# A change to a kernel

A Trainium2 kernel in raw Bass. Each change is traced through the code before it is run; then its result is given, and at the end why.

## The inputs

The reference program's inputs, by name, type and shape:

~~~text
x: float32 [2, 256, 48, 48]
L0_conv_ln_g: float32 [256]
L0_conv_ln_b: float32 [256]
L0_conv_skip_scale: float32 [1]
L0_conv_proj_W: float32 [256, 256]
L0_conv_proj_b: float32 [256]
L0_conv_in_W: float32 [64, 128]
L0_conv_conv_W: float32 [128, 1, 3, 3]
L0_conv_conv_b: float32 [128]
L0_conv_x_proj_W: float32 [4, 36, 128]
L0_conv_dt_W: float32 [4, 128, 4]
L0_conv_dt_b: float32 [4, 128]
L0_conv_A_logs: float32 [512, 16]
L0_conv_Ds: float32 [512]
L0_conv_onorm_g: float32 [128]
L0_conv_onorm_b: float32 [128]
L0_conv_out_W: float32 [128, 64]
L1_ffn_gate_w: float32 [256, 8]
L1_ffn_gate_b: float32 [8]
L1_ffn_W1: float32 [8, 256, 512]
L1_ffn_b1: float32 [8, 512]
L1_ffn_W2: float32 [8, 512, 256]
L1_ffn_b2: float32 [8, 256]
~~~

## The kernel

This version passes the check below. Parts that the changes do not touch are left out, as marked.

~~~python
import math
from contextlib import ExitStack
import concourse.bass as bass
from concourse import mybir
F32 = mybir.dt.float32
BF16 = mybir.dt.bfloat16
F32R = mybir.dt.float32r
U32 = mybir.dt.uint32
I32 = mybir.dt.int32
ALU = mybir.AluOpType
ACT = mybir.ActivationFunctionType
AX = mybir.AxisListType
B, C, H, W = 2, 256, 48, 48
L = H * W
NT = B * L
BR = 4
U = B * BR
DM = C // BR
D = 128
K = 4
R, N = 4, 16
WC = 768
NCH = L // WC
# ... lines 24 to 29 stand in the diff
NB = WC // 128
FLIP, HEAT = 10, 2
TT = 384
NTT = NT // TT
TPI = L // TT
KB = NT // 128
E, HF = 8, 512
HB = HF // 128
TILES = 2 * NT // 128 + E - 1
FAR = 8192
BROWS = 40
ROUND = 12582912.0
class Space:
    def __init__(self, nc, ctx, tag):
        self.nc, self.ctx, self.tag = nc, ctx, tag
    def sb(self, name, shape, dt=F32):
        return self.ctx.enter_context(self.nc.sbuf_tensor(f"{self.tag}_{name}", shape, dt))
    def ps(self, name, shape, dt=F32):
        return self.ctx.enter_context(self.nc.psum_tensor(f"{self.tag}_{name}", shape, dt))
    def sem(self, name):
        return self.nc.alloc_semaphore(f"{self.tag}_{name}")
def products(pe, out, highs, lows, start, stop):
    (wh, xh), (wl, xl) = highs, lows
    pe.matmul(out, wl, xh, start=start, stop=False)
    pe.matmul(out, wh, xl, start=False, stop=False)
    return pe.matmul(out, wh, xh, start=False, stop=stop)
# ... lines 56 to 64 stand in the diff
        a_log = s.sb("a_log", [D, K, N])
        a_exp = s.sb("a_exp", [D, K, N])
# ... lines 67 to 83 stand in the diff
        loads.append((keep["out_W"][:, :], w["out_W"]))
        loads.append((keep["ln_g"][:, :], w["ln_g"].rearrange("(h p) -> p h", h=2)))
        loads.append((keep["ln_b"][:, :], w["ln_b"].rearrange("(h p) -> p h", h=2)))
        loads.append((keep["proj_b"][:, :], w["proj_b"].rearrange("(h p) -> p h", h=2)))
        loads.append((keep["proj_W"][:, :, :], w["proj_W"].rearrange("(h p) n -> p h n", h=2)))
        loads.append((keep["skip"][:, :], w["skip_scale"].partition_broadcast(64)))
        loads.append((a_log[:, :, :], w["A_logs"].rearrange("(k d) n -> d k n", k=K)))
        n_loads = len(loads)
        block = ctx.enter_context(nc.Block())
        @block.sync
# ... lines 94 to 101 stand in the diff
            pool.memset(keep["ones"][:, :], 1.0).then_inc(pool_set, 1)
            pool.memset(keep["eps"][:, :], 1e-5).then_inc(pool_set, 1)
            pool.memset(keep["ln_2_20"][:, :], 20 * math.log(2.0))
            pool.memset(sel_f32[:, :, :], 0.0).then_inc(ones_set, 1)
            pool.wait_ge(ones_set, 2)
            pool.affine_select(out=keep["ident"][:, :], in_=keep["ident"][:, :], compare_op=ALU.not_equal,
                               fill=1.0, base=0, pattern=[[-1, 128]], channel_multiplier=1).then_inc(ident_set, 1)
            for part in range(2):
                pool.wait_ge(ident_set, part + 1)
                v = sel_f32[:, :, :]
                pool.affine_select(out=v, in_=v, compare_op=ALU.not_equal, fill=1.0, base=-N * part,
                                   pattern=[[-1, N], [0, 128]], channel_multiplier=1).then_inc(ident_set, 1)
            pool.wait_ge(ident_set, 3)
            pool.tensor_copy(keep["b_sel"][:, :, :], sel_f32[:, :, :])
# ... lines 116 to 150 stand in the diff
        s = Space(nc, ctx, tag)
        x = s.sb("x", [128, LN, 2, TT])
        xc = s.sb("xc", [128, LN, 2, TT])
        sq = s.sb("sq", [128, LN, 2, TT])
        sd = s.sb("sd", [128, LN, TT])
        rs = s.sb("rs", [128, LN, TT])
        ps_m = s.ps("ps_m", [128, LN, 512])
# ... lines 158 to 166 left out
        def _(sp):
            for ln in range(LN):
                sp.sem_inc(link[ln], 1)
                sp.sem_inc(gone[ln], 16)
            with sp.Fori(0, B) as b:
                with sp.Fori(0, TPI // LN) as i:
                    for ln in range(LN):
                        sp.wait_ge(link[ln], b * (STEP * TPI // LN) + i * STEP + 1)
                        sp.dma_start(x[:, ln, :, :], sv[b, i * LN + ln]).then_inc(came[ln], 16)
                    for ln in range(LN):
                        sp.wait_ge(link[ln], b * (STEP * TPI // LN) + i * STEP + STEP + 1)
# ... lines 178 to 194 left out
        def _(dve):
            with dve.Fori(0, NTT // LN) as i:
                for ln in range(LN):
                    dve.wait_ge(link[ln], i * STEP + 2)
                    mean = ps_m[:, ln, 0:TT].unsqueeze(1).to_broadcast([128, 2, TT])
                    dve.tensor_tensor(xc[:, ln, :, :], x[:, ln, :, :], mean, ALU.subtract).then_inc(link[ln], 1)
                for ln in range(LN):
                    dve.wait_ge(link[ln], i * STEP + 7)
                    inv = rs[:, ln, :].unsqueeze(1).to_broadcast([128, 2, TT])
                    dve.tensor_tensor(xc[:, ln, :, :], xc[:, ln, :, :], inv, ALU.mult).then_inc(link[ln], 1)
        @block.scalar
        def _(act):
            with act.Fori(0, NTT // LN) as i:
# ... lines 208 to 211 left out
                for ln in range(LN):
                    act.wait_ge(link[ln], i * STEP + 5)
                    act.activation(sd[:, ln, :], ps_v[:, ln, 0:TT], ACT.Ln, bias=keep["eps"][:, 0:1]).then_inc(link[ln], 1)
                for ln in range(LN):
                    act.wait_ge(link[ln], i * STEP + 6)
                    act.activation(rs[:, ln, :], sd[:, ln, :], ACT.Exp, scale=-0.5).then_inc(link[ln], 1)
                for ln in range(LN):
                    act.wait_ge(link[ln], i * STEP + 8)
                    for h in range(2):
                        last = act.activation(sq[:, ln, h, :], xc[:, ln, h, :], ACT.Identity,
                                              scale=keep["ln_g"][:, h:h + 1], bias=keep["ln_b"][:, h:h + 1])
                    last.then_inc(link[ln], 1)
def turned(x, at, size):
    return x.rearrange("p (w h) -> p h w", h=H)[:, at // W:(at + size) // W, :]
def like(x, view):
    return x if len(view.shape) == 2 else x.rearrange("p (a b) -> p a b", b=W)
# ... lines 228 to 455 stand in the diff
        ring = lambda name, n, shape=(128, WC), dt=F32: [s.sb(f"{name}{i}", list(shape), dt) for i in range(n)]
        CR, SR, PR, HR, DR, WR = 6, 2, 3, 6, 4, 2
        dd = ring("dd", 2, (128, 2, WC))
        cut = ring("cut", 2, dt=F32R)
        c_rep, b_rep = ring("c_rep", CR), ring("b_rep", SR)
        da, bu = ring("da", DR), ring("bu", SR)
        rows = ring("rows", 2, (N, WC))
        du_t = ring("du_t", 2, (128, WC + NB * N))
        warm = ring("warm", WR, (128, NB, 128))
        h, hc, y = ring("h", N), ring("hc", HR), ring("y", 2)
        ps_p = [s.ps(f"ps_p{i}", [128, 1024]) for i in range(PR)]
        ps_y = s.ps("ps_y", [128, 1024])
# ... lines 468 to 471 left out
        cut_clear, spread_done, ex_done, mult_done, bu_done, scan_done, hc_done, sum_done, y_taken = (
            s.sem(x) for x in ("cut_clear", "spread_done", "ex_done", "mult_done", "bu_done", "scan_done", "hc_done", "sum_done", "y_taken"))
# ... lines 474 to 490 left out
        def _(sp):
            def load_step(u, st, tile0):
# ... lines 493 to 495 left out
                sp.dma_start(dd[st % 2][:, :, :], P["dd"][u, k, cn]).then_inc(dd_here[st % 2], 16)
                sp.dma_start(cut[st % 2][0:2 * N, :].bitcast(F32), P["cut"][u, k, :, :, cn * WC:cn * WC + WC].rearrange("a n l -> (a n) l")).then_inc(dd_here[st % 2], 16)
# ... lines 498 to 508 left out
            def unit(u, first, last):
                for t in range(TILES):
                    st, n = divmod(t, N)
                    k, cn, _, _ = steps[st]
                    at = u * TILES + t
# ... lines 514 to 556 left out
        def _(pe):
# ... lines 558 to 582 left out
            def turn(u, t, first, last):
                slot_free(u, place(t), first, last)
                w = warm_at(t)
                pe.wait_ge(warm_done, u * NW + w + 1)
                for b in range(NB):
                    mm = pe.transpose(ps_p[place(t) % PR][:, b * 128:b * 128 + 128], warm[w % WR][:, b, :], keep["ident"][:, :])
                mm.then_inc(turned_done, 1)
# ... lines 590 to 623 left out
        def _(act):
# ... lines 625 to 634 left out
            def heat(u, t, first):
# ... lines 636 to 640 left out
                for b in range(NB):
                    at = WC + b * N + n
                    last = act.activation(warm[w % WR][:, b, :], du_t[st % 2][:, b * 128:b * 128 + 128], ACT.Identity,
                                          scale=du_t[st % 2][:, at:at + 1])
                last.then_inc(warm_done, 1)
            def unit(u, first, last):
                for t in range(TILES):
# ... lines 648 to 667 left out
                    if n in SOFT:
                        dst = ps_p[place(t) % PR][:, 0:WC]
# ... lines 670 to 676 left out
                    else:
                        dst = da[cool_at(t) % DR][:, :]
# ... lines 679 to 693 left out
        def _(dve):
# ... lines 695 to 701 left out
            def scan(u, t, first):
# ... lines 703 to 718 left out
                at = 0 if back else WC - 1
# ... lines 720 to 737 left out
        def _(pool):
            def drive(u, t, first):
                st, n = divmod(t, N)
                f = soft_at(t)
                pool.wait_ge(dd_here[st % 2], u * (48 * STEP // 2) + 48 * (st // 2) + 48)
                pool.wait_ge(b_here[f % SR], u * (16 * NS // SR) + 16 * (f // SR) + 16)
                if not (first and f < SR):
                    tile = next(x for x in range(-TILES, TILES) if x % N in SOFT and soft_at(x) == f - SR)
                    pool.wait_ge(scan_done, u * TILES + tile + 1 + 3)
                pool.tensor_tensor(bu[f % SR][:, :], dd[st % 2][:, 1, :], b_rep[f % SR][:, :], ALU.mult).then_inc(bu_done, 1)
# ... lines 748 to 770 left out
def merge_phase(nc, P, keep):
    LN = 6
    LAST = 13
    with ExitStack() as ctx:
# ... lines 775 to 777 left out
        xs = s.sb("xs", [128, 2, L])
# ... lines 779 to 817 left out
        def _(dve):
            with dve.Fori(0, U // 2) as i:
                for k in range(2):
                    dve.wait_ge(came[k], i * (16 * (K + 2)) + 16 * (K + 2))
                    for g in range(TL):
                        base = i * (2 * PU) + (k * PU + g * LAST + PU + 1)
                        for ln in range(LN):
                            at = (g * LN + ln) * TT
                            dve.wait_ge(link[ln], base)
                            dve.tensor_tensor(a[ln][:, :], y4[:, k, 0, at:at + TT], y4[:, k, 2, at:at + TT], ALU.add).then_inc(link[ln], 1)
                        for ln in range(LN):
                            at = (g * LN + ln) * TT
                            dve.wait_ge(link[ln], base + 1)
                            dve.scalar_tensor_tensor(yy[ln][:, :], xs[:, k, at:at + TT], keep["d_sum"][:, 0:1],
                                                     a[ln][:, :], ALU.mult, ALU.add).then_inc(link[ln], 1)
# ... lines 833 to 843 left out
                        for ln in range(LN):
                            at = (g * LN + ln) * TT
# ... lines 846 to 864 left out
        def _(act):
            with act.Fori(0, U // 2) as i:
                for k in range(2):
                    for g in range(TL):
# ... lines 869 to 878 left out
                        for ln in range(LN):
                            act.wait_ge(link[ln], base + 10)
                            act.activation(ya[ln][:, :], yy[ln][:, :], ACT.Identity, scale=keep["onorm_g"][:, 0:1],
                                           bias=keep["onorm_b"][:, 0:1]).then_inc(link[ln], 1)
# ... lines 883 to 902 left out
        at = lambda x, i, ln: x[:, :, bass.ds(i * (LN * TT) + ln * TT, TT)]
# ... lines 904 to 1003 left out
        hi_done, lo_done = s.sem("hi_done"), s.sem("lo_done")
# ... lines 1005 to 1072 left out
        ps_b = s.ps("ps_b", [128, LN, 512])
# ... lines 1074 to 1080 left out
        at = lambda x, i, ln: x[:, :, bass.ds(i * (LN * TT) + ln * TT, TT)]
# ... lines 1082 to 1180 left out
def gate_phase(nc, P, w, keep, xl, we):
    with ExitStack() as ctx:
        s = Space(nc, ctx, "gate")
        raw = [s.sb(f"raw{i}", [128, 2 * HF]) for i in range(2)]
        rows = s.sb("rows", [BROWS, HF + C])
        gw = s.sb("gw", [128, 2, E])
        gb = s.sb("gb", [128, E])
        xt = [s.sb(f"xt{i}", [128, 2, C]) for i in range(2)]
        small = lambda name, n=E, dt=F32: s.sb(name, [128, KB, n], dt)
        lg, top, dif = (small(n) for n in ("lg", "top", "dif"))
# ... lines 1191 to 1193 left out
        one = s.sb("one", [128, 2, KB, E])
# ... lines 1195 to 1199 left out
        ident = s.sb("ident", [128, 2, KB])
# ... lines 1201 to 1211 left out
        ps_c = s.ps("ps_c", [128, 2, 512])
        ps_r = s.ps("ps_r", [128, 2, 512])
        ps_i = s.ps("ps_i", [128, 512])
        loaded, gate_full, step_done, ex_done = s.sem("loaded"), s.sem("gate_full"), s.sem("step_done"), s.sem("ex_done")
# ... lines 1216 to 1231 left out
        def _(sp):
# ... lines 1233 to 1239 left out
            def weights(n):
                src, parts, _, _ = srcs[n]
# ... lines 1242 to 1253 left out
        def _(pool):
# ... lines 1255 to 1264 left out
            for n in range(2 * E):
                _, _, hi, lo = srcs[n]
# ... lines 1267 to 1296 left out
        def _(act):
            def cut(n):
                _, parts, hi, _ = srcs[n]
                act.wait_ge(raw_here[n % 2], 16 * (n // 2 + 1))
                act.activation(hi, raw[n % 2][:, :], ACT.Copy).then_inc(hi_cut, 1)
# ... lines 1302 to 1316 left out
        def _(dve):
            dve.wait_ge(rows_cut, 1)
            dve.tensor_tensor(we["rows"][32:32 + E, :], rows[32:32 + E, :], we["rows"][32:32 + E, :].bitcast(F32), ALU.subtract)
# ... lines 1320 to 1344 left out
            for c in range(2):
                at = iota[:, 0:KB]
# ... lines 1347 to 1377 left out
            for c in range(2):
                v = tot[:, :, c, :].rearrange("p e j -> p j e")
                last = dve.tensor_tensor(v, v, ps_r[:, c, 0:KB * E].rearrange("p (j e) -> p j e", e=E), ALU.add)
            last.then_inc(rank_done, 1)
            dve.wait_ge(rank_done, 9)
            for c in range(2):
                v = tot[:, :, c, :].rearrange("p e j -> p j e")
                last = dve.tensor_tensor(one[:, c, :, :], one[:, c, :, :], v, ALU.mult)
# ... lines 1386 to 1422 left out
            dve.tensor_copy(we["to"][:, :], ids[:, :])
def expert_phase(nc, P, keep, acc, we, out):
    with ExitStack() as ctx:
        s = Space(nc, ctx, "moe")
        ring = lambda name, n, shape, dt=F32: [s.sb(f"{name}{i}", shape, dt) for i in range(n)]
# ... lines 1428 to 1444 left out
        ov = out.rearrange("b (h p) y x -> b p h (y x)", h=2)
# ... lines 1446 to 1471 left out
        def _(sp):
# ... lines 1473 to 1476 left out
            def load(t):
                if t >= 2:
                    sp.wait_ge(both_done, BL * (t - 1))
                for c in range(2):
                    at = 1 + FAR * c + t * TT
# ... lines 1482 to 1579 left out
        def _(dve):
# ... lines 1581 to 1590 left out
            for i in range(TILES):
# ... lines 1592 to 1597 left out
                dve.tensor_tensor(v(h_lo[i % 2]), ps_t[i % 2][:, :], v(h_hi[i % 2]).bitcast(F32), ALU.subtract).then_inc(hl_done, 1)
            move_y(TILES - 1)
            def join(t):
                for a in range(BL):
                    dve.wait_ge(first_done, BL * t + a + 1)
                    v = yb[t % 2][:, 0, a, :]
                    dve.scalar_tensor_tensor(v, yb[t % 2][:, 1, a, :], we["v"][:, t * BL + a, 1:2], v, ALU.mult, ALU.add).then_inc(both_done, 1)
            def add(t):
                dve.wait_ge(acc_here, 16 * NTT)
                dve.wait_ge(back_done, t + 1)
                for h in range(2):
                    v = acc[:, h, t * TT:t * TT + TT]
                    last = dve.tensor_tensor(v, v, (ps_x if h == 0 else ps_h)[t % 2][:, 0:TT], ALU.add)
# ... lines 1611 to 1616 left out
def conv_attn_hybrid_kernel(nc, x, w0, w1, out):
    dram = lambda name, shape, dt=F32: nc.dram_tensor(name, shape, dt).ap()
    P = {
# ... lines 1620 to 1625 left out
        "z": dram("z_dram", (B, C, L)),
        "zn": dram("zn_dram", (B, C, L)),
        "x1": dram("x1_dram", (NTT, 128, 2, TT)),
        "x2": dram("x2_dram", (NTT, 128, 2, TT)),
        "xt": dram("xt_dram", (1 + NT, C)),
        "y2": dram("y2_dram", (2 * FAR + 1 + TILES * 128, C)),
    }
    with ExitStack() as ctx:
        s = Space(nc, ctx, "keep")
        shapes = {
            "ident": [128, 128], "ones_c": [128, 128], "ones": [128, 128], "eps": [128, 1], "ln_2_20": [128, 1],
            "ln_g": [128, 2], "ln_b": [128, 2], "proj_b": [128, 2], "proj_W": [128, 2, C],
# ... lines 1638 to 1645 stand in the diff
        with nc.cleanup_on_exit(), ExitStack() as mamba:
# ... lines 1647 to 1652 stand in the diff
            scan_phase(nc, P, keep)
            merge_phase(nc, P, keep)
        norm_phase(nc, "norm1", P["z"], P["zn"], keep)
        o_t = s.sb("o_t", [128, 2, NT])
        with ExitStack() as attn:
            f_hi, f_lo = (attn.enter_context(nc.sbuf_tensor(n, [128, 2, NT], F32R)) for n in ("f_hi", "f_lo"))
# ... lines 1659 to 1664 left out
        we["rows"], we["sel"] = s.sb("rows", [BROWS, HF + C], F32R), s.sb("sel", [BROWS, TILES])
# ... lines 1666 to 1686 left out
~~~

## The check

Each version is built for the chip and then run in the instruction-level simulator with its race detector on. The run must end, and the outputs must be finite and agree with the reference within bounds. A version can fail by a data race, a semaphore race, a deadlock, NaN or inf, wrong values, a read of memory that it has not written, or a refusal by the build. The simulator fills memory that was never written with NaN and refuses most reads of bytes that still belong to an earlier tile.

## Change 1, to the kernel above

~~~diff
--- before.py
+++ after.py
@@ -24,6 +24,8 @@
 HW_ = WC // 2
 STEPS = K * NCH
 PAIRS = 2
+STACK = 104
+PIECE = 512
 SOFT = (4, 12)
 WARM = (1, 3, 6, 8, 10, 13, 15)
 HARD = tuple(n for n in range(N) if n not in SOFT + WARM)
@@ -56,9 +58,8 @@
 def setup_phase(nc, P, w, keep):
     with ExitStack() as ctx:
         s = Space(nc, ctx, "setup")
-        dts_rows = s.sb("dts_rows", [R, K, D])
-        dtw_t = s.sb("dtw_t", [R, K, D])
-        bc_rows = s.sb("bc_rows", [2 * N, K, D])
+        dt_raw = s.sb("dt_raw", [STACK, K, D])
+        x_rows = s.sb("x_rows", [R + 2 * N, K, D])
         conv_taps = s.sb("conv_taps", [128, D, 9])
         in_w2 = s.sb("in_w2", [128, D])
         ds4 = s.sb("ds4", [D, K])
@@ -67,17 +68,19 @@
         sel_f32 = s.sb("sel_f32", [128, N, 128])
         ps_w = s.ps("ps_w", [128, 4, 512])
         loaded, ones_set, ident_set = s.sem("loaded"), s.sem("ones_set"), s.sem("ident_set")
-        weff_ps, bc_ps, exp_done, a_done = s.sem("weff_ps"), s.sem("bc_ps"), s.sem("exp_done"), s.sem("a_done")
-        pool_set, dve_done = s.sem("pool_set"), s.sem("dve_done")
+        bc_ps, exp_done, a_done = s.sem("bc_ps"), s.sem("exp_done"), s.sem("a_done")
+        pool_set, dt_clear, dt_here, dt_cut = s.sem("pool_set"), s.sem("dt_clear"), s.sem("dt_here"), s.sem("dt_cut")
         loads = []
-        loads.append((dts_rows[:, :, :], w["x_proj_W"][:, 0:R, :].rearrange("k c d -> c k d")))
-        loads.append((dtw_t[:, :, :], w["dt_W"].rearrange("k d r -> r k d")))
-        loads.append((bc_rows[:, :, :], w["x_proj_W"][:, R:, :].rearrange("k c d -> c k d")))
+        loads.append((x_rows[:, :, :], w["x_proj_W"].rearrange("k c d -> c k d")))
+        late = [(dt_raw[40:41, :, :], w["dt_b"].rearrange("(a k) d -> a k d", a=1))]
+        for r in range(2):
+            for at in (32, 96):
+                for k in (2 * r, 2 * r + 1):
+                    late.append((dt_raw[at + R * r:at + R * r + R, k, :], w["dt_W"][k].rearrange("d r -> r d")))
         for half in range(2):
             loads.append((in_w2[64 * half:64 * half + 64, :], w["in_W"]))
         loads.append((conv_taps[:, :, :], w["conv_W"].rearrange("d a y x -> (a d) (y x)").partition_broadcast(128)))
         loads.append((ds4[:, :], w["Ds"].rearrange("(k d) -> d k", k=K)))
-        loads.append((keep["dt_b"][:, :], w["dt_b"].rearrange("k d -> d k")))
         loads.append((keep["conv_b"][:, :], w["conv_b"].rearrange("(d a) -> d a", a=1)))
         loads.append((keep["onorm_g"][:, :], w["onorm_g"].rearrange("(d a) -> d a", a=1)))
         loads.append((keep["onorm_b"][:, :], w["onorm_b"].rearrange("(d a) -> d a", a=1)))
@@ -94,8 +97,13 @@
         def _(sp):
             for dst, src in loads:
                 sp.dma_start(dst, src, allow_slow_non_contiguous=True).then_inc(loaded, 16)
+            sp.wait_ge(dt_clear, 1)
+            for dst, src in late:
+                sp.dma_start(dst, src, allow_slow_non_contiguous=True).then_inc(dt_here, 16)
         @block.gpsimd
         def _(pool):
+            pool.memset(dt_raw[:, :, :], 0.0).then_inc(dt_clear, 1)
+            pool.memset(keep["w_bc"][:, :, :], 0.0).then_inc(pool_set, 1)
             pool.memset(keep["ident"][:, :], 0.0).then_inc(ones_set, 1)
             pool.memset(keep["ones_c"][:, :], 1.0 / C).then_inc(pool_set, 1)
             pool.memset(keep["ones_d"][:, :], 1.0 / D).then_inc(pool_set, 1)
@@ -116,35 +124,36 @@
         @block.tensor
         def _(pe):
             pe.wait_ge(loaded, 16 * n_loads)
+            pe.wait_ge(ident_set, 1)
             for k in range(K):
-                mm = pe.matmul(ps_w[:, k, 0:D], dts_rows[:, k, :], dtw_t[:, k, :], start=True, stop=True)
-            mm.then_inc(weff_ps, 1)
-            pe.wait_ge(ident_set, 1)
-            pe.wait_ge(dve_done, 1)
-            for k in range(K):
-                mm = pe.transpose(ps_w[:, k, 256:256 + 2 * N], bc_rows[:, k, :], keep["ident"][0:2 * N, 0:2 * N])
+                mm = pe.transpose(ps_w[:, k, 0:R + 2 * N], x_rows[:, k, :], keep["ident"][0:R + 2 * N, 0:R + 2 * N])
             mm.then_inc(bc_ps, 1)
         @block.scalar
         def _(act):
             act.wait_ge(loaded, 16 * n_loads)
             act.activation(a_exp[:, :, :], a_log[:, :, :], ACT.Exp).then_inc(exp_done, 1)
+            act.wait_ge(dt_here, 16 * len(late))
+            act.activation(keep["w_dt"][:, :, :], dt_raw[:, :, :], ACT.Copy).then_inc(dt_cut, 1)
         @block.vector
         def _(dve):
-            dve.wait_ge(weff_ps, 1)
-            dve.tensor_copy(keep["w_eff"][:, :, :], ps_w[:, :, 0:D]).then_inc(dve_done, 1)
             dve.wait_ge(exp_done, 1)
             dve.wait_ge(pool_set, 4)
+            dve.wait_ge(pool_set, 5)
             dve.tensor_scalar(keep["a_neg"][:, :, :], a_exp[:, :, :], -1.0, None, ALU.mult).then_inc(a_done, 1)
-            for dy in range(3):
+            for dx in range(3):
                 for half in range(2):
                     p = slice(64 * half, 64 * half + 64)
-                    dve.tensor_tensor(keep["w_pair"][p, dy, :], in_w2[p, :], conv_taps[p, :, 3 * dy + half], ALU.mult)
-                dve.tensor_tensor(keep["w_one"][:, dy, :], in_w2[0:64, :], conv_taps[0:64, :, 3 * dy + 2], ALU.mult)
+                    dve.tensor_tensor(keep["w_pair"][p, dx, :], in_w2[p, :], conv_taps[p, :, 3 * half + dx], ALU.mult)
+                dve.tensor_tensor(keep["w_one"][:, dx, :], in_w2[0:64, :], conv_taps[0:64, :, 6 + dx], ALU.mult)
             dve.tensor_reduce(keep["d_sum"][:, :], ds4[:, :], AX.X, ALU.add)
             dve.wait_ge(bc_ps, 1)
-            for r in range(2):
-                dve.tensor_copy(keep["w_bc"][:, :, :].rearrange("d p (b r n) -> d r p b n", b=2, r=2)[:, r],
-                                ps_w[:, 2 * r:2 * r + 2, 256:256 + 2 * N].rearrange("d p (b n) -> d p b n", b=2))
+            for p in range(PAIRS):
+                for k in range(2):
+                    d = p + 2 * k
+                    for to, at, n in ((N * k, R, N), (2 * N + R * k, 0, R), (4 * N + N * k, R + N, N)):
+                        dve.tensor_copy(keep["w_bc"][:, p, to:to + n], ps_w[:, d, at:at + n])
+            dve.wait_ge(dt_cut, 1)
+            dve.tensor_tensor(keep["w_dt_lo"][:, :, :], dt_raw[0:64, :, :], keep["w_dt"][0:64, :, :].bitcast(F32), ALU.subtract)
 def norm_phase(nc, tag, src, dst, keep):
     LN = 6
     with ExitStack() as ctx:
@@ -228,228 +237,271 @@
 def delta_phase(nc, P, keep):
     with ExitStack() as ctx:
         s = Space(nc, ctx, "delta")
-        pad = s.sb("pad", [128, 2, H + 2, W + 2])
-        xs = [s.sb(f"xs{i}", [128, L]) for i in range(2)]
+        img = [s.sb(f"img{i}", [128, L + 2 * W]) for i in range(2)]
+        xs = [s.sb(f"xs{i}", [128, L]) for i in range(3)]
         xt = [s.sb(f"xt{i}", [128, L]) for i in range(2)]
-        ring = lambda name: [s.sb(f"{name}{i}", [128, WC]) for i in range(3)]
-        mag, pos, lg, dm = ring("mag"), ring("pos"), ring("lg"), ring("dm")
-        dd = [s.sb(f"dd{i}", [128, 2, WC]) for i in range(3)]
-        bc = [s.sb(f"bc{i}", [4 * N, L]) for i in range(2)]
-        b_hi = [s.sb(f"b_hi{i}", [2 * N, L], F32R) for i in range(2)]
-        b_lo = [s.sb(f"b_lo{i}", [2 * N, L], F32R) for i in range(2)]
-        ps_a = [s.ps(f"ps_a{i}", [128, 2, 512]) for i in range(3)]
-        ps_b = s.ps("ps_b", [4 * N, 512])
-        ps_c = s.ps("ps_c", [128, 512])
-        cleared, x_done, xt_done = s.sem("cleared"), s.sem("x_done"), s.sem("xt_done")
-        img_here = [s.sem("img_here0"), s.sem("img_here1")]
-        xs_out = [s.sem("xs_out0"), s.sem("xs_out1")]
-        a_full, b_full, b_taken, c_full, c_taken = (s.sem(x) for x in ("a_full", "b_full", "b_taken", "c_full", "c_taken"))
-        mag_done, ex_done, lg_done, hi_done = (s.sem(x) for x in ("mag_done", "ex_done", "lg_done", "hi_done"))
-        dm_done, co_done, sm_done, delta_done = (s.sem(x) for x in ("dm_done", "co_done", "sm_done", "delta_done"))
-        du_done, lo_done = s.sem("du_done"), s.sem("lo_done")
-        dd_out = [s.sem(f"dd_out{i}") for i in range(3)]
+        bc = [s.sb(f"bc{i}", [6 * N, L]) for i in range(2)]
+        cut = [s.sb(f"cut{i}", [STACK, L], F32R) for i in range(2)]
+        mag = [s.sb(f"mag{i}", [128, PIECE]) for i in range(3)]
+        de = [s.sb(f"de{i}", [128, 2 * L]) for i in range(2)]
+        du = [s.sb(f"du{i}", [128, 2 * L]) for i in range(2)]
+        ps_a = [s.ps(f"ps_a{i}", [128, PIECE]) for i in range(3)]
+        ps_e = [s.ps(f"ps_e{i}", [128, PIECE]) for i in range(3)]
+        ps_b = s.ps("ps_b", [128, PIECE])
+        ps_c = s.ps("ps_c", [128, PIECE])
+        cleared, ones_set, xs_ready, xt_ready = s.sem("cleared"), s.sem("ones_set"), s.sem("xs_ready"), s.sem("xt_ready")
+        img_here = [s.sem(f"img_here{i}") for i in range(2)]
+        xs_out = [s.sem(f"xs_out{i}") for i in range(3)]
         bc_out = [s.sem(f"bc_out{i}") for i in range(2)]
+        dd_out = [s.sem(f"dd_out{i}") for i in range(2)]
+        a_full, b_full, c_full, c_taken = (s.sem(x) for x in ("a_full", "b_full", "c_full", "c_taken"))
+        even_taken, odd_taken, hi_done, lo_done = (s.sem(x) for x in ("even_taken", "odd_taken", "hi_done", "lo_done"))
+        mag_done, ex_done, dm_done, co_done, v_done = (s.sem(x) for x in ("mag_done", "ex_done", "dm_done", "co_done", "v_done"))
+        ln_done, de_done, du_done = (s.sem(x) for x in ("ln_done", "de_done", "du_done"))
         block = ctx.enter_context(nc.Block())
-        UP = U // 2
-        Q = STEPS
+        G = U * PAIRS
+        IG = 2 * L // PIECE
+        CG = 2 * NCH
+        LOGS = 3
+        SLOTS = (1, 2, 4, 5, 7, 8)
         src = P["xn"].rearrange("b (r c) l -> (b r) c l", r=BR)
-        halves = lambda x: x[:, :].rearrange("p (a b) -> p a b", a=2)
-        order = [(p + 2 * r, c) for p in range(PAIRS) for r in range(2) for c in range(NCH)]
         bcd = P["bc"].rearrange("u (r p) b n l -> u p b r n l", p=PAIRS)
         cutd = P["cut"].rearrange("u (r p) a n l -> u p a r n l", p=PAIRS)
+        def spans(i):
+            lo, hi = i * PIECE, i * PIECE + PIECE
+            if hi <= L or lo >= L:
+                return [(lo // L, lo % L, 0, PIECE)]
+            return [(0, lo, 0, L - lo), (1, 0, L - lo, PIECE)]
+        def blocks_for(i):
+            return min(TPI, -(-min(L, i * PIECE + PIECE) // TT))
+        def conv_block(g, i):
+            u, p = divmod(g, PAIRS)
+            unit = u + 1 if p == 0 else u + 2
+            return (unit, (3 if p == 0 else 0) + i // 3) if unit < U else None
+        def proj_block(g, i):
+            return (g + 1, SLOTS.index(i)) if i in SLOTS and g + 1 < G else None
         @block.sync
         def _(sp):
-            def load_image(n, k):
-                img = src[n].rearrange("c (h w) -> c h w", h=H)
-                for half in range(2):
-                    sp.dma_start(pad[64 * half:64 * half + 64, k, 1:H + 1, 1 - half:W + 1 - half], img).then_inc(img_here[k], 16)
-            def keep_bc(u, unit, p):
-                sp.wait_ge(b_taken, unit * Q + 6 * p + 6 + 1)
+            def load_image(u):
+                if u >= 2:
+                    sp.wait_ge(c_full, TPI * (u - 2) + TPI)
+                sp.dma_start(img[u % 2][0:64, W:W + L], src[u]).then_inc(img_here[u % 2], 16)
+                sp.dma_start(img[u % 2][64:128, 0:L], src[u]).then_inc(img_here[u % 2], 16)
+            def store_xs(u):
+                sp.wait_ge(xs_ready, u + 1)
+                sp.dma_start(P["xs"][u], xs[u % 3][:, :]).then_inc(xs_out[u % 3], 16)
+            def store_bc(g):
+                u, p = divmod(g, PAIRS)
+                sp.wait_ge(even_taken, 3 * g + 3)
+                sp.wait_ge(lo_done, TPI * g + TPI)
                 for b in range(2):
-                    sp.dma_start(bcd[u, p, b], bc[p][32 * b:32 * b + 32, :]).then_inc(bc_out[p], 16)
-                sp.wait_ge(lo_done, unit * PAIRS + p + 1)
-                for a, cut in enumerate((b_hi, b_lo)):
-                    sp.dma_start(cutd[u, p, a], cut[p][:, :].bitcast(F32)).then_inc(bc_out[p], 16)
-            def pair(i, last):
-                for k in range(2):
-                    unit = i * 2 + k
-                    sp.wait_ge(x_done, unit + 1)
-                    sp.dma_start(P["xs"][i * 2 + k], xs[k][:, :]).then_inc(xs_out[k], 16)
-                    if not last:
-                        load_image(i * 2 + (k + 2), k)
-                    for q, (d, c) in enumerate(order):
-                        t = k * Q + q
-                        sp.wait_ge(du_done, unit * Q + q + 2)
-                        sp.dma_start(P["dd"][i * 2 + k, d, c], dd[t % 3][:, :, :]).then_inc(dd_out[t % 3], 16)
-                        if q == 8:
-                            keep_bc(i * 2 + k, unit, 0)
-                    keep_bc(i * 2 + k, unit, 1)
+                    sp.dma_start(bcd[u, p, b], bc[g % 2][64 * b:64 * b + 32, :]).then_inc(bc_out[g % 2], 16)
+                for a in range(2):
+                    sp.dma_start(cutd[u, p, a], cut[g % 2][64 * a:64 * a + 32, :].bitcast(F32)).then_inc(bc_out[g % 2], 16)
+            def store_dd(g):
+                u, p = divmod(g, PAIRS)
+                for j in range(CG):
+                    r, c = divmod(j, NCH)
+                    sp.wait_ge(du_done, CG * g + j + 1)
+                    for k, x in enumerate((de, du)):
+                        sp.dma_start(P["dd"][u, p + 2 * r, c, :, k, :], x[g % 2][:, j * WC:j * WC + WC]).then_inc(dd_out[g % 2], 16)
             sp.wait_ge(cleared, 1)
+            load_image(0)
+            load_image(1)
+            store_xs(0)
+            load_image(2)
+            store_bc(0)
+            for g in range(G):
+                u, p = divmod(g, PAIRS)
+                if g:
+                    store_dd(g - 1)
+                if g + 1 < G:
+                    store_bc(g + 1)
+                if p == 0 and u + 1 < U:
+                    store_xs(u + 1)
+                    if u + 3 < U:
+                        load_image(u + 3)
+            store_dd(G - 1)
             for k in range(2):
-                load_image(k, k)
-            with sp.Fori(0, UP - 1) as i:
-                pair(i, False)
-            pair(UP - 1, True)
+                sp.wait_ge(dd_out[k], 32 * CG * (G // 2))
+                sp.wait_ge(bc_out[k], 64 * (G // 2))
             for k in range(3):
-                sp.wait_ge(dd_out[k], 16 * (U * Q // 3) + 16)
-            for k in range(2):
-                sp.wait_ge(bc_out[k], 64 * U + 64)
-                sp.wait_ge(xs_out[k], 16 * UP + 16)
+                sp.wait_ge(xs_out[k], 16 * ((U + 2 - k) // 3))
         @block.tensor
         def _(pe):
-            def convolve(unit, k, t):
+            def convolve(unit, t, first, last):
                 o = ps_c[:, 0:TT]
+                ov = o.rearrange("p (r w) -> p r w", w=W)
+                iv = img[unit % 2][:, :].rearrange("p (r w) -> p r w", w=W)
                 r0 = t * (TT // W)
-                pe.wait_ge(c_taken, unit * TPI + t + 1)
-                for dy in range(3):
-                    rows = slice(r0 + dy, r0 + dy + TT // W)
-                    pe.matmul(o, keep["w_pair"][:, dy, :], pad[:, k, rows, 0:W], start=dy == 0, stop=False)
-                    mm = pe.matmul(o, keep["w_one"][:, dy, :], pad[0:64, k, rows, 2:W + 2], start=False, stop=dy == 2)
-                mm.then_inc(c_full, 1)
-            def pair(i, last):
-                for k in range(2):
-                    unit = i * 2 + k
-                    pe.wait_ge(x_done, unit + 1)
-                    for q, (d, c) in enumerate(order):
-                        x = xs[k] if q < 6 else xt[k]
-                        if q == 6:
-                            pe.wait_ge(xt_done, unit + 1)
-                        pe.wait_ge(delta_done, unit * Q + q + 1)
-                        for h in range(2):
-                            at = c * WC + h * HW_
-                            mm = pe.matmul(ps_a[(k * Q + q) % 3][:, h, 0:HW_], keep["w_eff"][:, d, :], x[:, at:at + HW_], start=True, stop=True)
-                        mm.then_inc(a_full, 1)
-                        pe.wait_ge(b_taken, unit * Q + q + 1)
-                        at = (q % 6) * HW_
-                        pe.matmul(ps_b[:, 0:HW_], keep["w_bc"][:, q // 6, :], x[:, at:at + HW_], start=True, stop=True).then_inc(b_full, 1)
-                        if q % 2 == 1 and not (last and k):
-                            if q == 1:
-                                pe.wait_ge(img_here[(k + 1) % 2], i * 32 + 32 * k + 32)
-                            convolve(unit + 1, (k + 1) % 2, q // 2)
-            pe.wait_ge(img_here[0], 32)
+                RB = TT // W
+                if first == 0:
+                    if t == 0:
+                        pe.wait_ge(img_here[unit % 2], 32 * (unit // 2) + 32)
+                    pe.wait_ge(c_taken, unit * TPI + t)
+                taps = [(dx, one) for dx in (1, 0, 2) for one in range(2)]
+                for n in range(first, last):
+                    dx, one = taps[n]
+                    a, b = max(0, 1 - dx), min(W, W + 1 - dx)
+                    if one:
+                        lhs, rows, x = keep["w_one"][:, dx, :], slice(r0 + 2, r0 + 2 + RB), iv[0:64]
+                    else:
+                        lhs, rows, x = keep["w_pair"][:, dx, :], slice(r0, r0 + RB), iv
+                    mm = pe.matmul(ov[:, :, a:b], lhs, x[:, rows, a + dx - 1:b + dx - 1], start=n == 0, stop=n == 5)
+                if last == 6:
+                    mm.then_inc(c_full, 1)
+            def project(g, b):
+                u, p = divmod(g, PAIRS)
+                m = TPI * g + b
+                if b == 0:
+                    if p == 0:
+                        pe.wait_ge(xs_ready, u + 1)
+                    else:
+                        pe.wait_ge(xt_ready, u + 1)
+                if m:
+                    pe.wait_ge(lo_done, m)
+                    pe.wait_ge(even_taken, (m + 1) // 2)
+                x = xs[u % 3] if p == 0 else xt[u % 2]
+                pe.matmul(ps_b[0:6 * N, 0:TT], keep["w_bc"][:, p, :], x[:, b * TT:b * TT + TT], start=True, stop=True).then_inc(b_full, 1)
+            def expand(g, i):
+                n = g * IG + i
+                pe.wait_ge(hi_done, TPI * g + blocks_for(i))
+                pe.wait_ge(lo_done, TPI * g + blocks_for(i))
+                if n >= 3:
+                    pe.wait_ge(v_done, n - 2)
+                for r, at, a, b in spans(i):
+                    d = g % PAIRS + 2 * r
+                    pe.matmul(ps_a[n % 3][:, a:b], keep["w_dt"][:, d, :], cut[g % 2][:, at:at + b - a], start=True, stop=False)
+                    mm = pe.matmul(ps_a[n % 3][:, a:b], keep["w_dt_lo"][:, d, :], cut[g % 2][0:64, at:at + b - a], start=False, stop=True)
+                mm.then_inc(a_full, 1)
             for t in range(TPI):
-                convolve(0, 0, t)
-            with pe.Fori(0, UP - 1) as i:
-                pair(i, False)
-            pair(UP - 1, True)
+                convolve(0, t, 0, 6)
+            for t in range(3):
+                convolve(1, t, 0, 6)
+            pe.wait_ge(ones_set, 2)
+            for b in range(TPI):
+                project(0, b)
+            for g in range(G):
+                for i in range(IG):
+                    expand(g, i)
+                    if proj_block(g, i):
+                        project(*proj_block(g, i))
+                    if conv_block(g, i) and i % 3 < 2:
+                        convolve(*conv_block(g, i), 3 * (i % 3), 3 * (i % 3) + 3)
         @block.scalar
         def _(act):
-            def silu(unit, k):
-                act.wait_ge(c_taken, unit * TPI + TPI + 1)
-                act.activation(xs[k][:, :], xs[k][:, :], ACT.Silu, bias=keep["conv_b"][:, 0:1]).then_inc(x_done, 1)
-            def log(unit, k, q):
-                j = (k * Q + q) % 3
-                act.wait_ge(dm_done, unit * Q + q + 1)
-                act.activation(lg[j][:, :], dm[j][:, :], ACT.Ln, bias=1.0).then_inc(lg_done, 1)
-            def cut(unit, p):
-                act.wait_ge(b_taken, unit * Q + 6 * p + 6 + 1)
-                act.wait_ge(bc_out[p], unit * 64 + 64)
-                act.activation(b_hi[p][:, :], bc[p][0:2 * N, :], ACT.Copy).then_inc(hi_done, 1)
-            def pair(i, last):
-                for k in range(2):
-                    unit = i * 2 + k
-                    for q, (d, c) in enumerate(order):
-                        j = (k * Q + q) % 3
-                        act.wait_ge(a_full, unit * Q + q + 1)
-                        act.activation(halves(mag[j]), ps_a[j][:, :, 0:HW_], ACT.Abs, bias=keep["dt_b"][:, d:d + 1]).then_inc(mag_done, 1)
-                        act.activation(halves(pos[j]), ps_a[j][:, :, 0:HW_], ACT.Relu, bias=keep["dt_b"][:, d:d + 1]).then_inc(mag_done, 1)
-                        act.wait_ge(mag_done, unit * (2 * Q) + 2 * q + 2)
-                        act.activation(ps_a[j][:, :, 0:HW_], halves(mag[j]), ACT.Exp, scale=-1.0).then_inc(ex_done, 1)
-                        if q % 3 == 2:
-                            for r in range(q - 2, q + 1):
-                                log(unit, k, r)
-                        if q == 8:
-                            cut(unit, 0)
-                    cut(unit, 1)
-                    if not (last and k):
-                        silu(unit + 1, (k + 1) % 2)
-            for k in range(2):
-                act.sem_inc(xs_out[k], 16)
-                act.sem_inc(bc_out[k], 64)
-            for k in range(3):
-                act.sem_inc(dd_out[k], 16)
-            silu(0, 0)
-            with act.Fori(0, UP - 1) as i:
-                pair(i, False)
-            pair(UP - 1, True)
+            def silu(u):
+                act.wait_ge(c_taken, TPI * u + TPI)
+                act.activation(xs[u % 3][:, :], xs[u % 3][:, :], ACT.Silu, bias=keep["conv_b"][:, 0:1]).then_inc(xs_ready, 1)
+            def take_block(g, b):
+                m = TPI * g + b
+                act.wait_ge(b_full, m + 1)
+                if b == 0 and g >= 2:
+                    act.wait_ge(bc_out[g % 2], 64 * (g // 2))
+                    act.wait_ge(a_full, IG * (g - 1))
+                if m % 2 == 0:
+                    act.activation(bc[g % 2][:, b * TT:b * TT + TT], ps_b[0:6 * N, 0:TT], ACT.Copy).then_inc(even_taken, 1)
+                act.activation(cut[g % 2][0:40, b * TT:b * TT + TT], ps_b[0:40, 0:TT], ACT.Copy).then_inc(hi_done, 1)
+            def magnitude(n):
+                act.wait_ge(a_full, n + 1)
+                act.activation(mag[n % 3][:, :], ps_a[n % 3][:, :], ACT.Abs).then_inc(mag_done, 1)
+            def log(g, r):
+                act.wait_ge(co_done, IG * g + 3 * r + 3)
+                x = du[g % 2][:, r * 3 * PIECE:(r + 1) * 3 * PIECE]
+                act.activation(x, x, ACT.Ln, bias=1.0).then_inc(ln_done, 1)
+            silu(0)
+            act.wait_ge(ones_set, 2)
+            for b in range(TPI):
+                take_block(0, b)
+            magnitude(0)
+            for g in range(G):
+                for i in range(IG):
+                    n = g * IG + i
+                    if n + 1 < G * IG:
+                        magnitude(n + 1)
+                    act.wait_ge(mag_done, n + 1)
+                    if n >= 3:
+                        act.wait_ge(co_done, n - 2)
+                    act.activation(ps_e[n % 3][:, :], mag[n % 3][:, :], ACT.Exp, scale=-1.0).then_inc(ex_done, 1)
+                    if i + 1 < IG and proj_block(g, i + 1):
+                        take_block(*proj_block(g, i + 1))
+                for r in range(LOGS):
+                    log(g, r)
+                if g % PAIRS == 0 and g // PAIRS + 1 < U:
+                    silu(g // PAIRS + 1)
         @block.vector
         def _(dve):
-            def take_conv(unit, k, t):
+            def take_conv(unit, t):
+                if t == 0 and unit >= 3:
+                    dve.wait_ge(xs_out[unit % 3], 16 * (unit // 3))
+                    dve.wait_ge(du_done, CG * (PAIRS * (unit - 3) + 1))
+                    dve.wait_ge(xt_ready, unit - 2)
                 dve.wait_ge(c_full, unit * TPI + t + 1)
-                dve.tensor_copy(xs[k][:, t * TT:t * TT + TT], ps_c[:, 0:TT]).then_inc(c_taken, 1)
-            def correct(unit, k, q):
-                j = (k * Q + q) % 3
-                dve.wait_ge(dm_done, unit * Q + q + 1)
-                x = ps_a[j][:, :, 0:HW_]
-                dve.tensor_tensor(x, x, halves(dm[j]), ALU.subtract).then_inc(co_done, 1)
-            def add_log(unit, k, q):
-                j = (k * Q + q) % 3
-                dve.wait_ge(lg_done, unit * Q + q + 1)
-                dve.wait_ge(co_done, unit * Q + q + 1)
-                x = ps_a[j][:, :, 0:HW_]
-                dve.tensor_tensor(x, x, halves(lg[j]), ALU.add).then_inc(sm_done, 1)
-            def end(i, unit, k, q):
-                j = (k * Q + q) % 3
-                dve.wait_ge(sm_done, unit * Q + q + 1)
-                dve.wait_ge(dd_out[j], i * (16 * 2 * Q // 3) + 16 * ((k * Q + q) // 3) + 16)
-                dve.tensor_tensor(halves(dd[j][:, 0, :]), ps_a[j][:, :, 0:HW_], halves(pos[j]), ALU.add).then_inc(delta_done, 1)
-            def pair(i, last):
-                for k in range(2):
-                    unit = i * 2 + k
-                    def take_bc(q):
-                        p, at = q // 6, (q % 6) * HW_
-                        dve.wait_ge(b_full, unit * Q + q + 1)
-                        if q % 6 == 0:
-                            dve.wait_ge(bc_out[p], unit * 64 + 64)
-                        dve.tensor_copy(bc[p][:, at:at + HW_], ps_b[:, 0:HW_]).then_inc(b_taken, 1)
-                    for q in range(Q):
-                        j = (k * Q + q) % 3
-                        dve.wait_ge(ex_done, unit * Q + q + 1)
-                        dve.tensor_scalar(halves(dm[j]), ps_a[j][:, :, 0:HW_], 1.0, -1.0, ALU.add, ALU.add).then_inc(dm_done, 1)
-                        take_bc(q)
-                        if q % 2 == 1 and not (last and k):
-                            if q == 1:
-                                n = (k + 1) % 2
-                                dve.wait_ge(xs_out[n], i * 16 + 16 * k + 16)
-                                dve.wait_ge(du_done, unit * Q + 1)
-                            take_conv(unit + 1, (k + 1) % 2, q // 2)
-                        correct(unit, k, q)
-                        if q % 3 == 2:
-                            for r in range(q - 2, q + 1):
-                                add_log(unit, k, r)
-                                if r > q - 2:
-                                    end(i, unit, k, r - 1)
-                            end(i, unit, k, q)
-            dve.memset(pad[:, :, :, :], 0.0).then_inc(cleared, 1)
-            dve.sem_inc(delta_done, 3)
-            dve.sem_inc(du_done, 1)
-            dve.sem_inc(b_taken, 1)
-            dve.sem_inc(c_taken, 1)
+                dve.tensor_copy(xs[unit % 3][:, t * TT:t * TT + TT], ps_c[:, 0:TT]).then_inc(c_taken, 1)
+            def take_block(g, b):
+                m = TPI * g + b
+                dve.wait_ge(hi_done, m + 1)
+                if m % 2:
+                    dve.tensor_copy(bc[g % 2][:, b * TT:b * TT + TT], ps_b[0:6 * N, 0:TT]).then_inc(odd_taken, 1)
+                at = slice(b * TT, b * TT + TT)
+                dve.tensor_tensor(cut[g % 2][64:STACK, at], ps_b[0:40, 0:TT], cut[g % 2][0:40, at].bitcast(F32), ALU.subtract).then_inc(lo_done, 1)
+            for k in range(2):
+                dve.memset(img[k][:, :], 0.0)
+            for k in range(2):
+                last = dve.memset(cut[k][32:64, :].bitcast(F32), 1.0)
+                last.then_inc(ones_set, 1)
+            last = dve.memset(mag[0][:, 0:1], 0.0)
+            last.then_inc(cleared, 1)
             for t in range(TPI):
-                take_conv(0, 0, t)
-            with dve.Fori(0, UP - 1) as i:
-                pair(i, False)
-            pair(UP - 1, True)
+                take_conv(0, t)
+            for t in range(3):
+                take_conv(1, t)
+            for b in range(TPI):
+                take_block(0, b)
+            for g in range(G):
+                for i in range(IG):
+                    n = g * IG + i
+                    at = slice(i * PIECE, i * PIECE + PIECE)
+                    if i == 0 and g >= 2:
+                        dve.wait_ge(dd_out[g % 2], 32 * CG * (g // 2))
+                    dve.wait_ge(ex_done, n + 1)
+                    dve.tensor_scalar(du[g % 2][:, at], ps_e[n % 3][:, :], 1.0, -1.0, ALU.add, ALU.add).then_inc(dm_done, 1)
+                    if i + 1 < IG and proj_block(g, i + 1):
+                        take_block(*proj_block(g, i + 1))
+                    dve.wait_ge(dm_done, n + 1)
+                    dve.tensor_tensor(de[g % 2][:, at], ps_e[n % 3][:, :], du[g % 2][:, at], ALU.subtract).then_inc(co_done, 1)
+                    if conv_block(g, i) and i % 3 == 1:
+                        take_conv(*conv_block(g, i))
+                    dve.wait_ge(co_done, n + 1)
+                    dve.scalar_tensor_tensor(de[g % 2][:, at], ps_a[n % 3][:, :], 0.0, de[g % 2][:, at], ALU.max, ALU.add).then_inc(v_done, 1)
         @block.gpsimd
         def _(pool):
-            def lower(unit, p):
-                pool.wait_ge(hi_done, unit * PAIRS + p + 1)
-                pool.tensor_tensor(b_lo[p][:, :], bc[p][0:2 * N, :], b_hi[p][:, :].bitcast(F32), ALU.subtract).then_inc(lo_done, 1)
-            with pool.Fori(0, UP) as i:
-                for k in range(2):
-                    unit = i * 2 + k
-                    pool.wait_ge(x_done, unit + 1)
-                    for q, (d, c) in enumerate(order):
-                        t = k * Q + q
-                        x = xs[k] if q < 6 else xt[k]
-                        pool.wait_ge(delta_done, unit * Q + q + 1 + 3)
-                        pool.tensor_tensor(dd[t % 3][:, 1, :], dd[t % 3][:, 0, :], x[:, c * WC:c * WC + WC], ALU.mult).then_inc(du_done, 1)
-                        if q == 0:
-                            pool.tensor_copy(xt[k][:, :].rearrange("p (w h) -> p w h", h=H),
-                                             xs[k][:, :].rearrange("p (h w) -> p w h", h=H)).then_inc(xt_done, 1)
-                        if q == 8:
-                            lower(unit, 0)
-                    lower(unit, 1)
+            def turn(u):
+                pool.wait_ge(xs_ready, u + 1)
+                if u >= 2:
+                    pool.wait_ge(b_full, TPI * (PAIRS * (u - 2) + 2))
+                pool.tensor_copy(xt[u % 2][:, :].rearrange("p (w h) -> p w h", h=H),
+                                 xs[u % 3][:, :].rearrange("p (h w) -> p w h", h=H)).then_inc(xt_ready, 1)
+            def add_log(g, j):
+                at = slice(j * WC, j * WC + WC)
+                pool.wait_ge(ln_done, LOGS * g + j // 2 + 1)
+                pool.wait_ge(v_done, IG * g + (j * WC + WC - 1) // PIECE + 1)
+                pool.tensor_tensor(de[g % 2][:, at], de[g % 2][:, at], du[g % 2][:, at], ALU.add).then_inc(de_done, 1)
+            def drive(g, j):
+                u, p = divmod(g, PAIRS)
+                at, c = slice(j * WC, j * WC + WC), j % NCH
+                x = xs[u % 3] if p == 0 else xt[u % 2]
+                pool.wait_ge(de_done, CG * g + j + 1)
+                pool.tensor_tensor(du[g % 2][:, at], de[g % 2][:, at], x[:, c * WC:c * WC + WC], ALU.mult).then_inc(du_done, 1)
+            turn(0)
+            for g in range(G):
+                for j in range(CG + 1):
+                    if j < CG:
+                        add_log(g, j)
+                    if j:
+                        drive(g, j - 1)
+                if g % PAIRS == 0 and g // PAIRS + 1 < U:
+                    turn(g // PAIRS + 1)
 def scan_phase(nc, P, keep):
     with ExitStack() as ctx:
         s = Space(nc, ctx, "scan")
@@ -1638,8 +1690,8 @@
         }
         scan_shapes = {
             "ones_d": [128, 128], "a_neg": [D, K, N],
-            "w_eff": [128, K, D], "w_bc": [128, PAIRS, 4 * N], "w_pair": [128, 3, D], "w_one": [DM, 3, D],
-            "dt_b": [D, K], "conv_b": [D, 1], "onorm_g": [D, 1], "onorm_b": [D, 1], "out_W": [D, DM], "d_sum": [D, 1],
+            "w_bc": [128, PAIRS, 6 * N], "w_pair": [128, 3, D], "w_one": [DM, 3, D],
+            "conv_b": [D, 1], "onorm_g": [D, 1], "onorm_b": [D, 1], "out_W": [D, DM], "d_sum": [D, 1],
             "skip": [DM, 1],
         }
         keep = {name: s.sb(name, shape) for name, shape in shapes.items()}
@@ -1647,6 +1699,8 @@
             m = Space(nc, mamba, "layer0")
             keep |= {name: m.sb(name, shape) for name, shape in scan_shapes.items()}
             keep["b_sel"] = m.sb("b_sel", [128, N, 128], F32R)
+            keep["w_dt"] = m.sb("w_dt", [STACK, K, D], F32R)
+            keep["w_dt_lo"] = m.sb("w_dt_lo", [64, K, D], F32R)
             setup_phase(nc, P, w0, keep)
             norm_phase(nc, "norm0", x.rearrange("b c y x -> b c (y x)"), P["xn"], keep)
             delta_phase(nc, P, keep)
~~~

### Trace

1. Hunks in order.
 - Constants `STACK = 104`, `PIECE = 512`.
 - Setup buffers: `dt_raw` [104,4,128] and `x_rows` [36,4,128] replace three tiles. Nine `late` DMAs go on `dt_here`. `w_eff`, `dt_b`, `weff_ps` and `dve_done` go.
 - Setup bodies: Pool zeroes `dt_raw` and `w_bc`; PE transposes 36 rows; ACT cuts `w_dt`; DVE builds conv weights by dx, `w_bc` (96 columns) and `w_dt_lo`.
 - `delta_phase` rewritten: `img`, 3 `xs`, 2 `xt`, `bc` (96 rows), `cut` (104 rows), `de`/`du`, eight PSUM banks, loops unrolled over G=16, IG=9, CG=6.
 - Kernel shapes: `w_bc` widened, `w_dt` and `w_dt_lo` added.

2. Setup counts. `pool_set` is raised by `w_bc`, `ones_c`, `ones_d`, `ones` and `eps`: five, so `wait_ge(pool_set, 5)` is reachable and covers the `w_bc` zeroing before DVE copies over it. All five come from Pool alone. `late` has 1 + 2·2·2 = 9 entries, and ACT waits 16·9. The SP waits `dt_clear` before writing over the zeroes. `bc_ps` follows `loaded` and `ident_set` ≥ 1; 36 rows use `ident[0:36, 0:36]`.

3. Row maps. For d=p+2k, `w_bc` columns are 0:32 (B), 32:40 (dt), 64:96 (C), and 40:64 zero. `dt_raw` holds dt_W for d=0,1 in rows 32–35 and 96–99, for d=2,3 in 36–39 and 100–103, and bias in row 40. In `cut`, rows 0–39 are the high part, 64–103 the low part, and 40–63 are 1.0 from the DVE memset. Row 40 × 1.0 adds the bias, and rows 41–63 meet zero weights. `w_dt_lo` covers rows 0–63 including the bias. So each piece is w_hi·(x_hi+x_lo) + w_lo·x_hi, bias added. All 104 rows are written: is any column read too early? `blocks_for` gives 2,3,4,6,6… blocks, that is 768 columns for piece 0's 512 and 2304 for piece 3's 2048. Covered.

4. Convolution. Partitions 0–63 row r hold image row r−1, and 64–127 hold row r. `w_pair` with rows r0.. gives dy 0 and 1; `w_one` with r0+2 gives dy 2, its last row being 40+2+7=49, zeroed and never loaded. dx=0 writes columns 1:48 from 0:47; dx=2 writes 0:47 from 1:48. The first tap is dx=1, full width with `start`, so later partial writes accumulate on set bits. The six matmuls split over two i's, but the interleaved ones go to other banks, so no second start clears bank `ps_c`.

5. Piece 4 is the odd one: spans (0,2048,0,256) and (1,0,256,512). The second start clears the whole bank's bits, as the Trainium skill's PSUM page says, yet the first group is already finished, and clearing bits leaves its data.

6. Clearing. `cleared` is attached to the last DVE memset, a one-column write of `mag[0]`, behind the `img` memsets in a strict FIFO. Does ACT's first Abs into `mag[0]` race it? ACT's `silu(0)` waits `c_taken` ≥ 6, raised by DVE after the memset. Ordered.

7. `ps_b`. `project` m waits `lo_done` ≥ m and `even_taken` ≥ (m+1)//2. For m=1: 1 and 1; m=2: 2 and 1 (block 1 copied by DVE ahead of its `lo_done`). ACT's even copy precedes its cut, and DVE enters only at `hi_done` ≥ m+1, so the two never touch the bank together. The subtraction has one PSUM and one SBUF input, both from partition 0, writing 64–103.

8. `bc`/`cut` reuse. At g=2, b=0 ACT waits `bc_out[0]` ≥ 64 (four DMAs of `store_bc(0)`) and `a_full` ≥ 9 (all expands of g=0). DVE follows through `hi_done`. `store_bc(2)` cannot issue before that wait passed, so the threshold has one meaning.

9. Pieces. `expand` n waits `v_done` ≥ n−2, the last reader of `ps_a[n%3]` at n−3. Exp n waits `co_done` ≥ n−2, the last reader of `ps_e[n%3]`. The DVE Max step reads `ps_a` after `co_done` ← `ex_done` ← Abs, so ACT and DVE are apart on that bank. `dm_done` and `co_done` are waited before the same-engine re-reads. The arithmetic is e−dm + max(a,0) + ln(1+dm), the corrected softplus.

10. Logs. ACT log r covers 1536 columns after `co_done` 9g+3r+3. Pool chunk j waits `ln_done` 3g+j//2+1 and `v_done`: j=0 needs 2, j=5 needs 9. `drive` waits `de_done`. DMA follows `du_done`, behind the `de` add too. At g=2, DVE waits `dd_out[0]` ≥ 192 = 12 DMAs × 16.

11. `xs` and `xt`. Unit 3 overwrites `xs[0]`: DVE waits `xs_out[0]` ≥ 16, `du_done` ≥ 6 (drive of g=0) and `xt_ready` ≥ 1. PE's projections of g=0 were consumed by DVE itself. `turn(2)` waits `b_full` ≥ 12, the projection of g=1, while Pool's own drive of g=1 is earlier in its queue and covered by its `de_done` waits of g=2. Pool's reading of `xt` is ordered through `v_done` ← PE ← `xt_ready`.

12. Deadlock, first trips. ACT at g=0,i=0 needs expand 1, which needs only blocks; then it takes slot 1, which PE issues after expand 1. PE slot 2 needs `lo_done` from DVE iteration 0, which has only `ex_done` 1 to wait for. The conv at i=0 waits `c_taken` 9, met by the three early blocks of unit 1; DVE takes it at i=1, after PE's second half.
 Boundary: PE at g=1 slot 1 waits `xs_ready` 2; ACT does `silu(1)` after the g=0 logs, needing only DVE's i=7 take and i=8 correction. At g=2 slot 1, `xt_ready` 2 needs Pool to end g=0.

13. SP order. Step g=0 does `store_bc(1)`, `store_xs(1)`, `load_image(3)` (needs `c_full` 12, reached at PE g=0,i=7). Step 1 then stores dd 0, which DVE awaits only at g=2. Middle, g=8 (u=4): `load_image(7)` needs unit 5's conv, finished within g=8, and is used at g=11. Last: units stop at 7, `proj_block` is None at g=15. Tail waits: `xs_out` 48, 48, 32 for units 0/3/6, 1/4/7, 2/5; `dd_out` 1536; `bc_out` 512. All exact.

14. Space. Delta: 19200+27648+18432+18432+18432+6144+36864+36864 = 182016 bytes per partition. The keeps are about 3600 + 17200, making about 202800 against about 208 KiB usable (the Trainium skill's SBUF page); roughly 10 KiB remain. PSUM is 3+3+1+1 = 8 banks. The scan's keeps grow by about 2.3 KB; its printed rings sum near 154 KB. Merge's total cannot be formed from printed lines.

15. Consumers. `dd` is written [u,d,c,:,k,:], matching the scan's [128,2,WC] load. `cutd` gets rows 0–31 and 64–95, k-major then n, as before; `bcd` likewise. No printed line reads `w_eff` or `dt_b`. F32R bytes via `.bitcast(F32)` memset resemble the DMA form in the scan; whether the builder objects the printed lines do not say.

16. Weighing. No fault followed to a failure. The riskiest new access is the reuse of `cut[g % 2]` across PE, ACT, DVE and DMA, closed by `act.wait_ge(bc_out[g % 2], 64 * (g // 2))` with `act.wait_ge(a_full, IG * (g - 1))`. The residual risk is a space or operand rule in the builder. Forecast: it should pass.

Verdict before the run: it passes the check (chance of passing: 80 in 100).

### Result

The version passed the check. It also gave the right result on a Trainium2 chip.

## Why change 1 passed

A near version failed with a data race:

~~~text
RaceCondition: Single-core race (core 0)
WRITE(layer0_w_bc) without proper synchronization with prior op WRITE(layer0_w_bc) which is DVE instruction #1, but this WRITE is only synchronized with DVE instructions through #0.
Prior Instruction I-119 : DVE Memset wait:S[setup_pool_set]>=4 out=[dt.float32@layer0_w_bc_set:[[192, 128], [1, 192]]] mode=Const constant=0 
Current Instruction I-132 : DVE TensorCopy wait:S[setup_bc_ps]>=1 out=[dt.float32@layer0_w_bc_set:[[192, 128], [1, 16]]] in=[dt.float32@setup_ps_w_set+4:[[2048, 128], [1, 16]]] 
~~~

From that version to this one (the hunks that bear on the fault; 4 others are left out):

~~~diff
--- before.py
+++ after.py
@@ -104,4 +104,5 @@
         def _(pool):
             pool.memset(dt_raw[:, :, :], 0.0).then_inc(dt_clear, 1)
+            pool.memset(keep["w_bc"][:, :, :], 0.0).then_inc(pool_set, 1)
             pool.memset(keep["ident"][:, :], 0.0).then_inc(ones_set, 1)
             pool.memset(keep["ones_c"][:, :], 1.0 / C).then_inc(pool_set, 1)
@@ -138,5 +139,5 @@
             dve.wait_ge(exp_done, 1)
             dve.wait_ge(pool_set, 4)
-            dve.memset(keep["w_bc"][:, :, :], 0.0)
+            dve.wait_ge(pool_set, 5)
             dve.tensor_scalar(keep["a_neg"][:, :, :], a_exp[:, :, :], -1.0, None, ALU.mult).then_inc(a_done, 1)
             for dx in range(3):
~~~

The place where the near version broke was `keep["w_bc"]`, written twice: once whole with zeroes, then in column groups by `dve.tensor_copy(keep["w_bc"][:, p, to:to + n], ...)`. Columns 40:64 keep their zeroes, so the memset cannot go.

In the near version the zeroing was `dve.memset(keep["w_bc"][:, :, :], 0.0)`, with no increment. Its later copies waited only on `bc_ps`, which PE raises and which says nothing about that memset. The message names the pair: I-119, the DVE Memset, and I-132, the first TensorCopy (16 columns, source at +4, so `R`), synchronized only through DVE instruction #0 while the memset is #1. The deciding rule, that program order on the DVE does not order two writes, comes from the message. The skill's VectorE page states the like only for a read after a write.

Here Pool zeroes the tile with `.then_inc(pool_set, 1)` and DVE holds `dve.wait_ge(pool_set, 5)` ahead of the copies. Exactly five Pool memsets raise `pool_set`: `w_bc`, `ones_c`, `ones_d`, `ones`, `eps`. The full count therefore includes `w_bc`.

The given result also reports a correct chip run for this version. What the near version would do on a chip is not run.

The trace in hindsight. The forecast was right. Step 2 decided it: it counts five increments and says the wait "covers the `w_bc` zeroing before DVE copies over it", which is the edge the near version lacked. Step 16 ranked the reuse of `cut[g % 2]` as riskiest instead; its closing waits recount correctly (64 and 9 at g=2). One clause of step 12 is false, without harm: DVE iteration 0 does not have "only `ex_done` 1 to wait for", since its `take_block(1, 0)` also holds `dve.wait_ge(hi_done, m + 1)`, that is 7, before it raises `lo_done`; ACT raises that count right after its first Exp, so there is still no deadlock. The pass settles the two doubts left open: the `.bitcast(F32)` memset of step 15 is accepted, and merge's space, left unformed in step 14 for left-out lines, fits.

To carry over. When a tile is zeroed whole and then partly overwritten by the same engine, look for a semaphore between the two writes; if the zeroing moves to another engine, recount every increment of the awaited semaphore so that the threshold must include it.
